# A change to a kernel

A Trainium2 kernel in raw Bass. Each change is traced through the code before it is run; then its result is given, and at the end why.

## The inputs

From the reference program:

~~~python
kernel_name = 'mk_gnn_resnorm_d1_gnn_r8_6ab0a4'
_drawn_inputs = setup_inputs
def setup_inputs(seed: int=0):
    np.random.seed(seed)
    _w = jnp.asarray
    def _rec_inputs():
        import jax
        import jax.numpy as jnp
        _gk = jax.random.key(seed)
        x = -0.0005121 + 1.001 * jax.random.normal(jax.random.fold_in(_gk, 1), (6250, 64), jnp.float32)
        src = jax.random.randint(jax.random.fold_in(_gk, 2), (200000,), 0, 6250, jnp.int32)
        dst = jax.random.randint(jax.random.fold_in(_gk, 3), (200000,), 0, 6250, jnp.int32)
        _o = jnp.argsort(dst, stable=True)
        src = src[_o]
        dst = dst[_o]
        return (x, src, dst)
    x, src, dst = _rec_inputs()
    def _L0_gnn_setup():
        import jax, jax.numpy as jnp
        import numpy as np
        N_NODES = 6250
        N_EDGES = 100000
        IN_CH = 64
        HID = 128
        OUT_CH = 64
        BN_EPS = 1e-05
        key = jax.random.key(seed)
        k = jax.random.split(key, 6)
        x = jax.random.normal(k[0], (N_NODES, IN_CH), dtype=jnp.float32)
        edge_index = jax.random.randint(k[1], (2, N_EDGES), 0, N_NODES, dtype=jnp.int64)
        gamma = jnp.ones((IN_CH,), dtype=jnp.float32)
        beta = jnp.zeros((IN_CH,), dtype=jnp.float32)
        W1 = jax.random.normal(k[2], (2 * IN_CH, HID), dtype=jnp.float32) * 0.05
        b1 = jnp.zeros((HID,), dtype=jnp.float32)
        W2 = jax.random.normal(k[3], (HID, OUT_CH), dtype=jnp.float32) * 0.05
        b2 = jnp.zeros((OUT_CH,), dtype=jnp.float32)
        return {'x': x, 'edge_index': edge_index, 'gamma': gamma, 'beta': beta, 'W1': W1, 'b1': b1, 'W2': W2, 'b2': b2}
    _L0_gnn_all = _L0_gnn_setup()
    _L0_gnn_in = {k: v for k, v in _L0_gnn_all.items() if k in ('gamma', 'beta', 'W1', 'b1', 'W2', 'b2')}
    del _L0_gnn_all
    return {'x': x, 'src': src, 'dst': dst, 'L0_gnn_gamma': _L0_gnn_in['gamma'], 'L0_gnn_beta': _L0_gnn_in['beta'], 'L0_gnn_W1': _L0_gnn_in['W1'], 'L0_gnn_b1': _L0_gnn_in['b1'], 'L0_gnn_W2': _L0_gnn_in['W2'], 'L0_gnn_b2': _L0_gnn_in['b2']}
def setup_inputs(seed=0):
    import zlib
    import numpy as np
    out = dict(_drawn_inputs(seed))
    spreads = {'L0_gnn_gamma': (1.0, 0.2),
     'L0_gnn_beta': (0.0, 0.504),
     'L0_gnn_b1': (0.0, 0.1),
     'L0_gnn_b2': (0.0, 0.1)}
    factors = {}
    for name, (base, spread) in spreads.items():
        noise = np.random.default_rng([zlib.crc32(name.encode()), seed]).standard_normal(out[name].shape)
        drawn = base * np.exp(spread * noise) if base else spread * noise
        out[name] = jnp.asarray(drawn.astype(out[name].dtype))
    for name, factor in factors.items():
        out[name] = (out[name] * factor).astype(out[name].dtype)
    return out
~~~

## The kernel

This version passes the check below. Parts that the changes do not touch are left out, as marked.

~~~python
import concourse.bass as bass
import concourse.mybir as mybir
import numpy as np
from contextlib import ExitStack
def edge_conv_program(nc, x, src, dst, gamma, beta, W1, b1, W2, b2, out):
    f32, i32, bf16 = mybir.dt.float32, mybir.dt.int32, mybir.dt.bfloat16
    ALU, ACT, AX = mybir.AluOpType, mybir.ActivationFunctionType, mybir.AxisListType
    P = 128
    N, C = x.shape
    E = src.shape[0]
    HID = W1.shape[1]
    C1 = C + 1
    TG = 4
    GE = TG * P
    WI = 2
    WE = WI * GE
    SL = 42
    NPC = 3
    SR = SL * NPC
    WB = 7
    NI = -(-E // (2 * WE)) * WI
    NW = -(-(NI // WI) // WB) * WB
    NI = NW * WI
    S = NW * WE
    BASE = (0, E - S)
    TILES = S // P
    SB = 112
    NB = TILES // SB
    PN, TN = P, -(-N // P)
# ... lines 30 to 32 left out
    AG = -(-TH // TG)
    AU = 2 * AG - (TN % 2 if TH % TG == 1 else 0)
# ... lines 35 to 71 stand in the diff
        return sum(16 * TG * sides(gathered[q]) for q in range(g % NX, g + 1, NX))
    keys_dram = nc.dram_tensor("keys_dram", [NW, 2 * WE], bf16, kind="Internal").ap()
    reset_dram = nc.dram_tensor("reset_dram", [NW, 2 * WE], bf16, kind="Internal").ap()
# ... lines 75 to 77 left out
    with ctx:
        def sb(name, shape, dt=f32):
            return ctx.enter_context(nc.sbuf_tensor(name, shape, dt))
        def pb(name, shape, dt=f32):
            return ctx.enter_context(nc.psum_tensor(name, shape, dt))
        def sem(name):
            return ctx.enter_context(nc.semaphore(name))
        ident = sb("ident", [P, P])
        ones = sb("ones", [P, P])
        eps_col = sb("eps_col", [P, 1])
# ... lines 88 to 103 left out
        last_key = sb("last_key", [P, NI, TG, 2])
# ... lines 105 to 109 left out
        in_order = sb("in_order", [1, 1], i32)
# ... lines 111 to 117 stand in the diff
        w_a = sb("w_a", [P, HID])
        w_b = sb("w_b", [P, HID])
        w_ab = sb("w_ab", [P, HID])
        w_xs = sb("w_xs", [P, HID])
        w2 = sb("w2", [HID, C])
        b1c = sb("b1c", [HID, 1])
        bias1 = sb("bias1", [HID, 1])
        b2b = sb("b2b", [P, C])
# ... lines 126 to 128 left out
        oh = sb("oh", [P, NOH, 2 * GE], bf16)
# ... lines 130 to 132 left out
        kb = sb("kb", [P, NS, 2 * WE], bf16)
        rb = sb("rb", [P, NS, WE], bf16)
# ... lines 135 to 141 stand in the diff
        norm = sb("norm", [ROWS, 5, WB])
        best = sb("best", [P, 1 + N])
        pair_ix = sb("pair_ix", [P, 2], i32)
        pair = sb("pair", [P, 2, C])
        dst_row = sb("dst_row", [1, P], i32)
        col_row = sb("col_row", [1, P], i32)
        msg = sb("msg", [C1, P])
# ... lines 149 to 155 left out
        xn = late[:, :].rearrange("p (t c) -> p t c", c=C)
        xn_v = late[:, :].rearrange("p (q a) -> p q a", q=TH)
        xf = late[0:C, 0:2 * P]
# ... lines 159 to 165 stand in the diff
        keys = hid[0:NW, 0, :, :].rearrange("p h e -> p (h e)").bitcast(bf16).rearrange("p (h e) -> p h e", h=2)
        reset = hid[0:NW, 1, :, :].rearrange("p h e -> p (h e)").bitcast(bf16).rearrange("p (h e) -> p h e", h=2)
        step = step_t[0:NW, :, :]
        sums = step_t[:, :, :].rearrange("p h e -> p (h e)")[0:ROWS, 0:WB * C].rearrange("p (w c) -> p w c", c=C)
# ... lines 170 to 175 left out
        src_f = rb[:, :, :].rearrange("p s e -> p (s e)").bitcast(f32)[0:SB, 0:2 * NB * P]\
            .rearrange("p (h b e) -> p h b e", h=2, b=NB)
# ... lines 178 to 200 stand in the diff
        LAST_GROUPS = [(i, h) for i in range(WI) for h in range(2)]
        consts_ready, ones_ready, zeros_ready = sem("consts_ready"), sem("ones_ready"), sem("zeros_ready")
        cols_ready = sem("cols_ready")
        x_hi, x_rest, x_mid, x_lo = sem("x_hi"), sem("x_rest"), sem("x_mid"), sem("x_lo")
# ... lines 205 to 214 left out
        last_r_ready, last_ps, last_ready = sem("last_r_ready"), sem("last_ps"), sem("last_ready")
# ... lines 216 to 224 left out
        rst_in = [sem(f"rst_in{s}") for s in range(NS)]
        aw_in = [sem(f"aw_in{s}") for s in range(NS)]
        xwin_in = sem("xwin_in")
        src_b_in, node_key_ready, node_ps = sem("src_b_in"), sem("node_key_ready"), sem("node_ps")
        oh_ready, segment_ps = sem("oh_ready"), sem("segment_ps")
        distance, onehot_ready, pick_ready = sem("distance"), sem("onehot_ready"), sem("pick_ready")
        x_ps, x_sb = sem("x_ps"), sem("x_sb")
# ... lines 232 to 239 stand in the diff
        g_hid_ps, g_hid_sb, g_msg_ps, g_msg = sem("g_hid_ps"), sem("g_hid_sb"), sem("g_msg_ps"), sem("g_msg")
# ... lines 241 to 258 left out
        def _(sp):
# ... lines 260 to 294 left out
            sp.dma_start(xp_dram[N:N + SL, :], zeros_f[0:SL, :]).then_inc(xp_out, 16)
            sp.wait_ge(src_f_ready, 2)
            load_src(0)
            def load_keys(w):
                s = w % NS
# ... lines 300 to 308 stand in the diff
                sp.wait_ge(a_lo, min(2 * g + 2, AU))
                for p0, p1 in ((0, 112), (112, PN)):
# ... lines 311 to 349 left out
            with sp.If(windowed == 1):
# ... lines 351 to 364 left out
                for w in range(NW):
# ... lines 366 to 368 left out
                    if segment < PICKED and (w + 1) * WI > first_step[segment - 1] - 5:
                        load_src(segment)
# ... lines 371 to 383 stand in the diff
                    sp.wait_ge(g_step, b * 6 + 2)
                    sp.dma_start(xblk[:, :], x[bass.ds(first, P), :]).then_inc(g_x_in, 16)
                    sp.wait_ge(g_y, b + 1)
                    sp.dma_start(out[bass.ds(first, P), :], yblk[:, :]).then_inc(g_out, 16)
# ... lines 388 to 390 left out
        def _(pool):
# ... lines 392 to 417 left out
            with pool.If(windowed == 1):
# ... lines 419 to 425 left out
                pool.wait_ge(y_ready, LB // WB + 1)
# ... lines 427 to 434 stand in the diff
                    pool.wait_ge(rows_in[u], landed(u))
# ... lines 436 to 444 left out
        def _(act):
# ... lines 446 to 469 left out
            act.wait_ge(xt_pads_ready, 4)
# ... lines 471 to 477 stand in the diff
            act.wait_ge(std_in, 1)
            act.activation(bn[:, 2:3], bn[:, 1:2], ACT.Sqrt).then_inc(std_ready, 1)
# ... lines 480 to 497 left out
                split_mid(u)
# ... lines 499 to 505 stand in the diff
                    act.wait_ge(node_ps, m)
                act.activation(node_key, src_b, ACT.Identity, bias=node0[0:PN, :]).then_inc(node_key_ready, 1)
            def window_onehot(k):
                w, i = divmod(k, WI)
# ... lines 510 to 517 stand in the diff
                act.wait_ge(distance, k + 1)
                act.activation(onehot[:, k % 2, :, :], onehot[:, k % 2, :, :], ACT.Relu, bias=ones[0:SR, 0:1],
                               scale=-1.0).then_inc(onehot_ready, 1)
# ... lines 521 to 530 left out
            with act.If(windowed == 1):
# ... lines 532 to 576 stand in the diff
                        take_rows(k - 2)
                    if k + 1 in gathered and k < LAST:
                        take_x(k + 1)
# ... lines 580 to 586 stand in the diff
                        node_keys(segment)
# ... lines 588 to 590 left out
                    if k in ends:
                        norm_square(*ends[k])
# ... lines 593 to 605 stand in the diff
                    act.dma_start(pair_ix[:, 0:1], src[bass.ds(first, P)].rearrange("(p a) -> p a", a=1)).then_inc(g_in, 16)
                    act.dma_start(pair_ix[:, 1:2], dst[bass.ds(first, P)].rearrange("(p a) -> p a", a=1)).then_inc(g_in, 16)
                    act.dma_start(dst_row[:, :], dst[bass.ds(first, P)].rearrange("(a e) -> a e", a=1)).then_inc(g_in, 16)
# ... lines 609 to 623 left out
        def _(dve):
            done = [0]
            def chain(ins):
                done[0] += 1
                ins.then_inc(dve_step, 1)
                dve.wait_ge(dve_step, done[0])
# ... lines 630 to 639 left out
            dve.wait_ge(src_ps, 1)
# ... lines 641 to 647 stand in the diff
            dve.memset(xs[:, 0, :, 1, :], 0.0).then_inc(zeros_ready, 1)
            dve.sem_inc(g_merged, 1)
            dve.wait_ge(consts_ready, 5)
            dve.tensor_scalar(node0[:, :], part_col[:, :], -float(TN), 0.5, ALU.mult, ALU.add).then_inc(cols_ready, 1)
# ... lines 652 to 732 left out
            chain(dve.tensor_scalar(order[:, 4:5], first_f[:, 1, LB - 1:LB], -1.0, float(N - SL), ALU.mult, ALU.add))
            dve.wait_ge(order_ps, 1)
# ... lines 735 to 741 stand in the diff
            chain(dve.tensor_tensor(tail_far[0:ROWS, :], tail_f[0:ROWS, :], ps_tail[:, 1:WB + 1], ALU.is_ge))
            dve.scalar_tensor_tensor(tail_ix[0:ROWS, :], tail_far[0:ROWS, :], FAR, tail_f[0:ROWS, :], ALU.mult, ALU.add).then_inc(tail_ready, 1)
# ... lines 744 to 754 left out
            with dve.If(windowed == 1):
                def take_nodes(m):
                    dve.wait_ge(node_key_ready, m + 1)
                    if m > 0:
                        dve.wait_ge(oh_ready, m * TN)
                    dve.tensor_copy(ps_k[0:PN, :], node_key.bitcast(f32)).then_inc(node_ps, 1)
                    dve.wait_ge(node_ps, m + 1)
# ... lines 762 to 801 stand in the diff
                def norm_var(n, c0, c1):
                    dve.wait_ge(end_sq, n + 1)
                    dve.tensor_reduce(norm[:, 2, c0:c1], y[:, c0:c1, :], AX.X, ALU.add).then_inc(end_step, 1)
                def norm_scale(n, c0, c1):
# ... lines 806 to 882 stand in the diff
                dve.memset(best[0:C, :], SCALE).then_inc(g_msg, 1)
                dve.memset(best[C:C1, :], 0.0).then_inc(g_msg, 1)
                dve.memset(msg[C:C1, :], 1.0).then_inc(g_msg, 1)
                def edge_tile(i, first):
                    dve.wait_ge(g_in, i * 48 + 48)
# ... lines 888 to 894 stand in the diff
                        dve.wait_ge(g_merged, i * P + e + 1)
                        dve.tensor_tensor(best[0:C1, bass.ds(node, 1)], best[0:C1, bass.ds(node, 1)], msg[:, bass.ds(e, 1)],
# ... lines 897 to 920 left out
        def _(pe):
# ... lines 922 to 981 left out
            pe.matmul(ps_tail[64:ROWS, :], ones[0:1, 0:SL], first_f[:, 1, LB:NW + 1], start=True, stop=True).then_inc(tail_ps, 1)
            pe.wait_ge(weights_ready, 2)
            pe.wait_ge(tail_ready, 1)
            pe.wait_ge(ones_ready, 4)
# ... lines 986 to 1016 stand in the diff
                    for t in range(TG):
                        last = pe.transpose(ps_x[:, t * P:(t + 1) * P], xs[:, g % NX, t, :, :].rearrange("p h c -> p (h c)"), ident[:, :])
                    last.then_inc(x_ps, 1)
# ... lines 1020 to 1101 stand in the diff
                    gathered = pe.to_reg(i * 32 + 32)
                    pe.wait_ge(consts_ready, 4)
                    pe.wait_ge(g_pair_in, gathered)
                    for side in range(2):
                        last = pe.transpose(ps_x[0:C, side * P:(side + 1) * P], pair[:, side, :], ident[:, :])
                    last.then_inc(g_x_ps, 1)
                    pe.wait_ge(g_x_sb, i + 1)
# ... lines 1109 to 1115 stand in the diff
                    pe.wait_ge(g_block, b + 1)
                    pe.transpose(ps_acc[:, 0:C1], msg[:, :], ident[0:C1, 0:C1]).then_inc(g_acc_ps, 1)
                node_blocks(pe, node_block)
_INS = ["x", "src", "dst", "L0_gnn_gamma", "L0_gnn_beta", "L0_gnn_W1", "L0_gnn_b1", "L0_gnn_W2", "L0_gnn_b2"]
def kernel(**inputs):
# ... lines 1121 to 1124 left out
    for name in _INS:
        a = np.ascontiguousarray(inputs[name])
        arrays[f"in_{name}"] = a
        args.append(nc.dram_tensor(f"in_{name}", a.shape, mybir.dt.from_np(a.dtype), kind="ExternalInput").ap())
# ... lines 1129 to 1132 left out
~~~

## The check

Each version is built for the chip and then run in the instruction-level simulator with its race detector on. The run must end, and the outputs must be finite and agree with the reference within bounds. A version can fail by a data race, a semaphore race, a deadlock, NaN or inf, wrong values, a read of memory that it has not written, or a refusal by the build. The simulator fills memory that was never written with NaN and refuses most reads of bytes that still belong to an earlier tile.

## Change 1, to the kernel above

~~~diff
--- before.py
+++ after.py
@@ -35,37 +35,43 @@
     AS = 4
     NOH = 14
     AHEAD = 6
-    PICKED = 27
+    PICKED = 24
     REST = 8
     NX = 12
     NS = 4
     LB = NW - WB
-    GROUPS = [(w, w + WB) for w in range(0, LB, WB)] + [(LB, NW - 2), (NW - 2, NW - 1), (NW - 1, NW)]
+    GROUPS = [(w, w + WB) for w in range(0, LB, WB)] + [(LB, NW - 2), (NW - 2, NW)]
     ROWS = 64 + SL
     SCALE = -(2.0 ** 112)
     EPS = 1e-5
     FAR = 1.0e6
     GT = -(-E // P)
-    ND = 8
+    ND = 6
+    NR = 2 * C + 1
+    CUTS = (0, 3, 5, WB)
     assert C == 64 and HID == P and S <= E < 2 * S and TILES == NB * SB and 0 < LR < TN and PN * TN <= N + SL and TN == 2 * TH - 1 and NW <= P
     assert E - S >= 1 and 2 * S - E >= GE and SB % TG == 0
     total = PICKED * TN
-    picked, fill, tiles, taken_at = [], [], 0, []
+    picked, fill, tiles = [], [], 0
     for k in range(NI):
         if tiles == (len(picked) + 1) * TN:
             picked.append(k + 1)
         want = total * max(k - 1, 0) // (NI - REST) - tiles
-        want = max(0, min(want, 8, (len(picked) + 1) * TN - tiles, total - tiles))
-        fill.append([0, want, 0, 0] if k + 1 in picked else [want, 0, 0, 0])
-        for place in range(4):
-            taken_at += [(k, place)] * fill[k][place]
-        tiles += want
+        fill.append(max(0, min(want, 8, (len(picked) + 1) * TN - tiles, total - tiles)))
+        tiles += fill[k]
+    ahead = [min(total, max(sum(fill[0:k + 1]) + AHEAD, min(k + 1, 2) * NOH // 2)) for k in range(NI + 1)]
     gathered = [k for k in range(NI) if k not in picked]
+    sub_of, sub_ends = {}, {}
+    for w in range(NW):
+        a = max(c for c in CUTS if c <= w % WB)
+        sub_of[w] = w % WB - a
+        if w % WB + 1 in CUTS:
+            sub_ends[w * WI + WI + 2] = (a, w % WB + 1)
     ends = {w1 * WI + 2: (n, w0 % WB, w0 % WB + w1 - w0) for n, (w0, w1) in enumerate(GROUPS)}
-    lone = [ends.pop(NI)[0:2], ends.pop(NI + 2)[0:2]]
     LAST = NI - 3
     first_step = [0] + [k + 1 for k in picked]
-    assert len(picked) == PICKED and tiles == total and picked[-1] < LAST and GROUPS[-3][1] * WI + 2 == NI - 2
+    assert len(picked) == PICKED and tiles == total and picked[-1] < LAST and GROUPS[-2][1] * WI + 2 == NI - 2
+    assert all(ahead[k] - NOH <= sum(fill[0:k]) for k in range(NI + 1)) and all(fill[k] == 0 for k in range(2))
     def sides(k):
         return 1 if k == 0 else 2
     def landed(g):
@@ -111,7 +117,7 @@
         tail_ix = sb("tail_ix", [P, WB], i32)
         tail_f = sb("tail_f", [P, WB])
         tail_far = sb("tail_far", [P, WB])
-        xtab = sb("xtab", [P, NPC, TN, C], bf16)
+        xtab = sb("xtab", [P, TN, NPC, C], bf16)
         late = sb("late", [P, 2 * TH * C])
         part = sb("part", [P, C])
         part_sq = sb("part_sq", [P, C])
@@ -135,7 +141,7 @@
         aw = sb("aw", [SR, NS, 2, HID], bf16)
         hid = sb("hid", [HID, 2, 2, GE])
         runmax = sb("runmax", [P, 2, GE])
-        rows = sb("rows", [P, 2, TG * 2, C1])
+        rows = sb("rows", [P, 2, TG, NR])
         xwin = sb("xwin", [ROWS, WB, C])
         bias2 = sb("bias2", [ROWS, WB, C])
         y = sb("y", [ROWS, WB, C])
@@ -159,7 +165,9 @@
         node_key = best[0:PN, 0:GE].bitcast(bf16)
         xg = best[:, GE:3 * GE].rearrange("p (u e) -> p u e", u=2)
         onehot = best[0:SR, 3 * GE:5 * GE].bitcast(bf16).rearrange("p (u h e) -> p u h e", u=2, h=2)
-        pick = best[:, 5 * GE:5 * GE + 2 * TG * 2 * SL].rearrange("p (u n s) -> p u n s", u=2, s=SL)
+        pick = best[:, 5 * GE:7 * GE].rearrange("p (u n s) -> p u n s", u=2, s=64)
+        pick_cols = best[:, 5 * GE:7 * GE].rearrange("p (u t m) -> p u t m", u=2, t=TG)
+        xp = best[:, 7 * GE:9 * GE].rearrange("p (h e) -> p h e", h=2)
         a_st = oh[:, :, :].rearrange("p n e -> p (n e)")[:, 0:2 * AS * TG * NPC * HID]\
             .rearrange("p (s t h w c) -> p s t h w c", s=AS, t=TG, h=2, w=NPC)
         a_rows = a_st[:, :, :, :, :, :].rearrange("p s t h w c -> p s (t h) (w c)")
@@ -178,23 +186,22 @@
         last_r = best[0:NW, 8 * GE:8 * GE + 2 * WE].rearrange("p (h e) -> p h e", h=2)
         ps_x = pb("ps_x", [P, GE])
         ps_h = pb("ps_h", [HID, 2, GE])
-        ps_m = pb("ps_m", [P, GE])
+        ps_mr = pb("ps_mr", [P, GE])
         ps_acc = pb("ps_acc", [P, GE])
-        ps_g = pb("ps_g", [P, GE])
-        ps_r = pb("ps_r", [P, GE])
+        ps_g = pb("ps_g", [P, 2, GE])
         ps_k = pb("ps_k", [P, GE])
-        acc_v = ps_acc[0:ROWS, 0:WB * C1].rearrange("p (w c) -> p w c", c=C1)
         slots_ps = ps_acc[:, GE - SL:GE]
         slots_v = slots_ps.rearrange("p (a n) -> p a n", a=1).to_broadcast([P, TG * 2, SL])
         ps_xt = [ps_x, ps_k]
-        ps_a = [ps_x, ps_m, ps_k, ps_r]
+        ps_a = [ps_x, ps_mr, ps_k, ps_g[:, 1, :]]
         ps_order = ps_acc[0:1, 0:1]
         node_keys_ps = ps_k[0:PN, :].bitcast(bf16)
-        ps_sum = ps_g[:, 0:1]
-        ps_var = ps_g[:, 1:2]
-        ps_bias = ps_g[:, 2:3]
-        ps_slot = ps_m[0:SR, 0:1]
-        ps_tail = ps_m[0:ROWS, 0:WB + 1]
+        ps_sum = ps_g[:, 0, 0:1]
+        ps_var = ps_g[:, 0, 1:2]
+        ps_bias = ps_g[:, 0, 2:3]
+        ps_slot = ps_mr[0:SR, 0:1]
+        ps_tail = ps_mr[0:ROWS, 0:WB + 1]
+        last_keys_ps = ps_acc[:, 0:TG * NW]
         ps_src = [ps_h[:, 0, :], ps_h[:, 1, :]]
         X_PARTS = [(0, 3 * TG), (3 * TG, TH)]
         SRC_GROUPS = [(1, 3), (3, 5), (5, NB)]
@@ -232,8 +239,7 @@
         hid_ps, hid_sb = sem("hid_ps"), sem("hid_sb")
         msg_ps, turn_ps, run_ready = sem("msg_ps"), sem("turn_ps"), sem("run_ready")
         rows_sb = sem("rows_sb")
-        acc_ps, acc_free = sem("acc_ps"), sem("acc_free")
-        lone_step, lone_sq, lone_std = sem("lone_step"), sem("lone_sq"), sem("lone_std")
+        acc_ps, added = sem("acc_ps"), sem("added")
         end_step, end_sq, end_std, xwin_used = sem("end_step"), sem("end_sq"), sem("end_std"), sem("xwin_used")
         y_ready, y_out, tail_out = sem("y_ready"), sem("y_out"), sem("tail_out")
         g_in, g_pair_in, g_x_ps, g_x_sb = sem("g_in"), sem("g_pair_in"), sem("g_x_ps"), sem("g_x_sb")
@@ -300,9 +306,8 @@
                 sp.dma_start(kb[0:SR, s, :], keys_dram[w:w + 1, :].to_broadcast([SR, 2 * WE])).then_inc(key_in[s], 16)
             def load_resets(w):
                 s = w % NS
-                for h in range(2):
-                    sp.dma_start(rb[h * C:(h + 1) * C, s, :],
-                                 reset_dram[w:w + 1, h * WE:(h + 1) * WE].to_broadcast([C, WE])).then_inc(rst_in[s], 16)
+                pair = bass.AP(tensor=reset_dram.tensor, offset=w * 2 * WE, ap=[[WE, 2], [0, C], [1, WE]])
+                sp.dma_start(rb[:, s, :], pair).then_inc(rst_in[s], 16)
             table = a_dram[0:PN * TN, :, :].rearrange("(p t) w c -> p t (w c)", t=TN)
             for g in range(AG):
                 t0, t1 = 2 * g * TG, min(TN, 2 * g * TG + 2 * TG)
@@ -371,13 +376,14 @@
                         segment += 1
                     if w >= WB and w % WB == 1:
                         load_nodes(w // WB)
+                    if w >= WB and w % WB == 2:
                         store_nodes(w // WB - 1)
                 sp.wait_ge(y_out, 32 * LB)
                 sp.wait_ge(tail_out, 16 * WB)
             with sp.Else():
                 sp.wait_ge(xp_out, 16)
                 sp.wait_ge(key_in[0], 16)
-                sp.wait_ge(rst_in[0], 32)
+                sp.wait_ge(rst_in[0], 16)
                 for s in range(AS):
                     sp.wait_ge(a_out[s], 32 * len(range(s, AG, AS)))
                 def node_block(b, first):
@@ -427,8 +433,8 @@
                 pool.wait_ge(y_out, 32 * LB)
                 for p in range(WB - 2):
                     scatter(p)
+                pool.wait_ge(y_ready, len(GROUPS))
                 for p in range(WB - 2, WB):
-                    pool.wait_ge(y_ready, LB // WB + p - WB + 4)
                     scatter(p)
             with pool.Else():
                 for u in range(NX):
@@ -471,7 +477,7 @@
             act.activation(squares, xt, ACT.Square, bias=stat[:, AG + 1:AG + 2], accum_out=stat[:, AG + 2:AG + 3]).then_inc(sq_ready, 1)
             def x_hi_piece(g):
                 t0, t1 = g * TG, min(TN, g * TG + TG)
-                act.activation(xtab[0:PN, 0, t0:t1, :], xn[0:PN, t0:t1, :], ACT.Copy).then_inc(x_hi, 1)
+                act.activation(xtab[0:PN, t0:t1, 0, :], xn[0:PN, t0:t1, :], ACT.Copy).then_inc(x_hi, 1)
             for g in range(4):
                 x_hi_piece(g)
             act.wait_ge(warm, 1)
@@ -499,7 +505,7 @@
             last_v = last_key[:, :, :, :].rearrange("p (w i) t h -> p t w i h", i=WI)
             def last_piece(n, i, h):
                 act.wait_ge(last_ps, n + 1)
-                act.activation(last_v[:, :, :, i, h], ps_r[:, 0:TG * NW].rearrange("p (t w) -> p t w", w=NW), ACT.Copy).then_inc(last_ready, 1)
+                act.activation(last_v[:, :, :, i, h], last_keys_ps.rearrange("p (t w) -> p t w", w=NW), ACT.Copy).then_inc(last_ready, 1)
             def node_keys(m):
                 act.wait_ge(src_b_in, 32 * m + 32)
                 if m > 0:
@@ -510,8 +516,6 @@
                 s = w % NS
                 if i == 0:
                     act.wait_ge(key_in[s], 16 * (w // NS + 1))
-                if k >= 2:
-                    act.wait_ge(hid_ps, k - 1)
                 act.activation(onehot[:, k % 2, :, :],
                                kb[0:SR, s, :].rearrange("p (h e) -> p h e", h=2)[:, :, i * GE:(i + 1) * GE],
                                ACT.Abs, bias=minus_key[0:SR, :]).then_inc(distance, 1)
@@ -532,45 +536,33 @@
                 def x_mid_piece(g):
                     t0, t1 = g * TG, min(TN, g * TG + TG)
                     act.wait_ge(x_rest, g + 1)
-                    act.activation(xtab[0:PN, 1, t0:t1, :], xn[0:PN, t0:t1, :], ACT.Copy).then_inc(x_mid, 1)
+                    act.activation(xtab[0:PN, t0:t1, 1, :], xn[0:PN, t0:t1, :], ACT.Copy).then_inc(x_mid, 1)
                 def norm_square(n, c0, c1):
-                    act.wait_ge(end_step, n * ND + 6)
+                    act.wait_ge(end_step, n * ND + 4)
                     if n > 0:
                         act.wait_ge(y_out, 32 * WB * min(n, LB // WB))
                     act.activation(y[:, c0:c1, :], bias2[:, c0:c1, :], ACT.Square).then_inc(end_sq, 1)
                 def norm_std(n, c0, c1):
-                    act.wait_ge(end_step, n * ND + 7)
+                    act.wait_ge(end_step, n * ND + 5)
                     act.activation(norm[:, 3, c0:c1], norm[:, 2, c0:c1], ACT.Sqrt, bias=eps_col[0:ROWS, :], scale=1.0 / C).then_inc(end_std, 1)
-                act.wait_ge(x_ps, 1)
-                act.activation(xg[:, 0, :], ps_x[:, :], ACT.Copy).then_inc(x_sb, 1)
-                def lone_square(n, c):
-                    act.wait_ge(lone_step, n * 5 + 4)
-                    act.wait_ge(y_out, 32 * LB)
-                    act.activation(y[:, c, :], sums[:, c, :], ACT.Square, bias=norm[:, 1, c:c + 1],
-                                   accum_out=norm[:, 2, c:c + 1]).then_inc(lone_sq, 1)
-                    act.wait_ge(lone_sq, n + 1)
-                    act.activation(norm[:, 3, c:c + 1], norm[:, 2, c:c + 1], ACT.Sqrt, bias=eps_col[0:ROWS, :], scale=1.0 / C).then_inc(lone_std, 1)
+                def take_x(k):
+                    act.wait_ge(x_ps, gathered.index(k) + 1)
+                    act.activation(xg[:, k % 2, :], ps_x[:, :], ACT.Copy).then_inc(x_sb, 1)
+                def take_picked(k):
+                    act.wait_ge(segment_ps, picked.index(k) + 1)
+                    act.activation(xp, ps_g[:, :, :], ACT.Copy).then_inc(x_sb, 1)
                 def take_rows(j):
                     act.wait_ge(turn_ps, j + 1)
-                    act.activation(rows[:, j % 2, :, 0:C], ps_r[:, :].rearrange("p (t c) -> p t c", c=C),
+                    act.activation(rows[:, j % 2, :, 0:2 * C], ps_mr[:, :].rearrange("p (t c) -> p t c", t=TG),
                                    ACT.Copy).then_inc(rows_sb, 1)
-                def take_x(k):
-                    act.wait_ge(x_ps, gathered.index(k) + 1)
-                    if k >= 2:
-                        act.wait_ge(hid_ps, k - 1)
-                    act.activation(xg[:, k % 2, :], ps_x[:, :], ACT.Copy).then_inc(x_sb, 1)
                 def hidden(k):
                     act.wait_ge(hid_ps, k + 1)
-                    if k >= 2:
-                        act.wait_ge(msg_ps, k - 1)
-                    for h in range(2):
-                        act.activation(hid[:, k % 2, h, :], ps_h[:, h, :], ACT.Relu, bias=bias1[:, :]).then_inc(hid_sb, 1)
+                    act.activation(hid[:, k % 2, :, :], ps_h[:, :, :], ACT.Relu, bias=bias1[:, :]).then_inc(hid_sb, 1)
+                take_x(0)
                 segment = 1
                 for k in range(NI - 1):
                     if k + 1 in picked:
-                        act.wait_ge(segment_ps, picked.index(k + 1) + 1)
-                        act.wait_ge(hid_ps, k)
-                        act.activation(xg[:, (k + 1) % 2, :], ps_g[:, :], ACT.Copy).then_inc(x_sb, 1)
+                        take_picked(k + 1)
                     if 1 <= k <= 2:
                         last_piece(2 * k - 1, *LAST_GROUPS[2 * k - 1])
                     if k >= 2:
@@ -580,7 +572,10 @@
                     hidden(k)
                     if k <= 1:
                         last_piece(2 * k, *LAST_GROUPS[2 * k])
-                    window_onehot(k + 1)
+                    if k == 0:
+                        window_onehot(1)
+                    if k + 2 < NI:
+                        window_onehot(k + 2)
                     for g in range(2 * k, min(2 * k + 2, XG)):
                         x_mid_piece(g)
                     if segment < PICKED and k == first_step[segment - 1] + 1:
@@ -593,13 +588,12 @@
                     if k - 1 in ends:
                         norm_std(*ends[k - 1])
                 take_rows(NI - 3)
-                norm_std(*ends[NI - 2])
                 take_rows(NI - 2)
                 take_x(NI - 1)
                 hidden(NI - 1)
-                lone_square(0, lone[0][1])
                 take_rows(NI - 1)
-                lone_square(1, lone[1][1])
+                norm_square(*ends[NI + 2])
+                norm_std(*ends[NI + 2])
             with act.Else():
                 def edge_tile(i, first):
                     act.wait_ge(g_merged, i * P + 1)
@@ -641,7 +635,7 @@
             first_ix = ps_src[0][:, 0:2 * SB].rearrange("p (h q) -> p q h", h=2)
             for q0, q1 in ((0, TG), (TG, SB)):
                 dve.tensor_copy(src_ix[:, 0, q0:q1, :], first_ix[:, q0:q1, :]).then_inc(src_ix_ready, 1)
-            dve.memset(rows[:, :, :, C:C1], 1.0).then_inc(ones_ready, 1)
+            dve.memset(rows[:, :, :, 2 * C:NR], 1.0).then_inc(ones_ready, 1)
             dve.memset(eps_col[:, :], EPS).then_inc(ones_ready, 1)
             dve.memset(runmax[:, 1, GE - 1:GE], SCALE).then_inc(ones_ready, 1)
             dve.memset(xwin[:, :, :], 0.0).then_inc(zeros_ready, 1)
@@ -735,7 +729,6 @@
             chain(dve.tensor_scalar(order[:, 5:6], ps_order, -1.0, None, ALU.mult))
             chain(dve.tensor_reduce(order[:, 6:7], order[:, 1:6], AX.X, ALU.min))
             dve.tensor_scalar(in_order[:, :], order[:, 6:7], 0.0, None, ALU.is_ge).then_inc(flag_ready, 1)
-            chain(dve.memset(ps_acc[:, 0:GE - SL], 0.0))
             chain(dve.tensor_copy(slots_ps, slot_row[:, :]))
             dve.wait_ge(tail_ps, 1)
             chain(dve.tensor_scalar(tail_f[0:ROWS, :], ps_tail[:, 0:WB], slot0[0:ROWS, :], None, ALU.add))
@@ -762,40 +755,37 @@
                 def x_rest_piece(g):
                     t0, t1 = g * TG, min(TN, g * TG + TG)
                     dve.wait_ge(x_hi, g + 1)
-                    dve.tensor_tensor(xn[0:PN, t0:t1, :], xn[0:PN, t0:t1, :], xtab[0:PN, 0, t0:t1, :], ALU.subtract).then_inc(x_rest, 1)
+                    dve.tensor_tensor(xn[0:PN, t0:t1, :], xn[0:PN, t0:t1, :], xtab[0:PN, t0:t1, 0, :], ALU.subtract).then_inc(x_rest, 1)
                 def x_lo_piece(g):
                     t0, t1 = g * TG, min(TN, g * TG + TG)
                     dve.wait_ge(x_mid, g + 1)
-                    dve.tensor_tensor(xtab[0:PN, 2, t0:t1, :], xn[0:PN, t0:t1, :], xtab[0:PN, 1, t0:t1, :], ALU.subtract).then_inc(x_lo, 1)
+                    dve.tensor_tensor(xtab[0:PN, t0:t1, 2, :], xn[0:PN, t0:t1, :], xtab[0:PN, t0:t1, 1, :], ALU.subtract).then_inc(x_lo, 1)
                 def node_onehot(n):
                     if n % TN == 0:
                         take_nodes(n // TN)
-                    if n >= NOH:
-                        step, place = taken_at[n - NOH]
-                        if place == 1:
-                            dve.wait_ge(turn_ps, step - 1)
-                        else:
-                            dve.wait_ge(msg_ps, step if place == 0 else step + 1)
                     dve.tensor_scalar(oh[0:PN, n % NOH, :], node_keys_ps, n % TN + 0.5, None, ALU.is_equal).then_inc(oh_ready, 1)
+                def add_bias(c0, c1):
+                    wn = c1 - c0
+                    acc_v = ps_acc[:, 0:wn * NR].rearrange("p (w c) -> p w c", c=NR)
+                    dve.tensor_tensor(bias2[:, c0:c1, :], acc_v[0:ROWS, :, 2 * C:NR].to_broadcast([ROWS, wn, C]),
+                                      b2b[0:ROWS, :].rearrange("p (a c) -> p a c", a=1).to_broadcast([ROWS, wn, C]),
+                                      ALU.mult).then_inc(added, 1)
+                    subs[0] += 1
+                    dve.wait_ge(added, subs[0] * 3 - 2)
+                    for p0, p1 in ((0, 64), (64, ROWS)):
+                        dve.tensor_tensor(sums[p0:p1, c0:c1, :], acc_v[p0:p1, :, p0:p0 + C], bias2[p0:p1, c0:c1, :], ALU.add).then_inc(added, 1)
                 def norm_sum(n, c0, c1):
                     wn = c1 - c0
-                    dve.wait_ge(acc_ps, n + 1)
-                    dve.tensor_tensor(bias2[:, c0:c1, :], acc_v[:, c0:c1, C:C1].to_broadcast([ROWS, wn, C]),
-                                      b2b[0:ROWS, :].rearrange("p (a c) -> p a c", a=1).to_broadcast([ROWS, wn, C]),
-                                      ALU.mult).then_inc(end_step, 1)
-                    dve.wait_ge(end_step, n * ND + 1)
-                    dve.tensor_tensor(sums[:, c0:c1, :], acc_v[:, c0:c1, 0:C], bias2[:, c0:c1, :], ALU.add).then_inc(end_step, 1)
-                    dve.wait_ge(end_step, n * ND + 2)
-                    dve.sem_inc(acc_free, 1)
+                    dve.wait_ge(added, subs[0] * 3)
                     dve.wait_ge(xwin_in, 32 * WB * min(n + 1, NW // WB))
                     dve.scalar_tensor_tensor(sums[:, c0:c1, :], sums[:, c0:c1, :], 0.0, xwin[:, c0:c1, :], ALU.max, ALU.add)\
                         .then_inc(end_step, 1)
-                    dve.wait_ge(end_step, n * ND + 3)
+                    dve.wait_ge(end_step, n * ND + 1)
                     dve.sem_inc(xwin_used, 1)
                     dve.tensor_reduce(norm[:, 0, c0:c1], sums[:, c0:c1, :], AX.X, ALU.add).then_inc(end_step, 1)
-                    dve.wait_ge(end_step, n * ND + 4)
+                    dve.wait_ge(end_step, n * ND + 2)
                     dve.tensor_scalar(norm[:, 1, c0:c1], norm[:, 0, c0:c1], 1.0 / C, None, ALU.mult).then_inc(end_step, 1)
-                    dve.wait_ge(end_step, n * ND + 5)
+                    dve.wait_ge(end_step, n * ND + 3)
                     dve.tensor_tensor(bias2[:, c0:c1, :], sums[:, c0:c1, :],
                                       norm[:, 1, c0:c1].rearrange("p (w a) -> p w a", a=1).to_broadcast([ROWS, wn, C]),
                                       ALU.subtract).then_inc(end_step, 1)
@@ -806,77 +796,55 @@
                     wn = c1 - c0
                     dve.wait_ge(end_std, n + 1)
                     dve.reciprocal(norm[:, 4, c0:c1], norm[:, 3, c0:c1]).then_inc(end_step, 1)
-                    dve.wait_ge(end_step, n * ND + 8)
+                    dve.wait_ge(end_step, n * ND + 6)
                     dve.tensor_tensor(y[:, c0:c1, :], bias2[:, c0:c1, :],
                                       norm[:, 4, c0:c1].rearrange("p (w a) -> p w a", a=1).to_broadcast([ROWS, wn, C]),
                                       ALU.mult).then_inc(y_ready, 1)
-                def lone_sum(n, group):
-                    g, c = group
-                    dve.wait_ge(acc_ps, g + 1)
-                    dve.scalar_tensor_tensor(sums[:, c, :], b2b[0:ROWS, :], acc_v[:, c, C:C1], acc_v[:, c, 0:C], ALU.mult, ALU.add).then_inc(lone_step, 1)
-                    dve.wait_ge(lone_step, n * 5 + 1)
-                    dve.sem_inc(acc_free, 1)
-                    dve.wait_ge(xwin_in, 32 * NW)
-                    dve.scalar_tensor_tensor(sums[:, c, :], sums[:, c, :], 0.0, xwin[:, c, :], ALU.max, ALU.add).then_inc(lone_step, 1)
-                    dve.wait_ge(lone_step, n * 5 + 2)
-                    dve.tensor_reduce(norm[:, 0, c:c + 1], sums[:, c, :], AX.X, ALU.add).then_inc(lone_step, 1)
-                    dve.wait_ge(lone_step, n * 5 + 3)
-                    dve.tensor_scalar(norm[:, 1, c:c + 1], norm[:, 0, c:c + 1], -1.0 / C, None, ALU.mult).then_inc(lone_step, 1)
-                def lone_scale(n, group):
-                    c = group[1]
-                    dve.wait_ge(lone_std, n + 1)
-                    dve.reciprocal(norm[:, 4, c:c + 1], norm[:, 3, c:c + 1]).then_inc(lone_step, 1)
-                    dve.wait_ge(lone_step, n * 5 + 5)
-                    dve.tensor_scalar(y[:, c, :], sums[:, c, :], norm[:, 1, c:c + 1], norm[:, 4, c:c + 1], ALU.add, ALU.mult).then_inc(y_ready, 1)
-                n = done_pe = 0
-                for k in range(NI + 2):
-                    if k < NI:
-                        done_pe += sum(fill[k])
-                    upto = min(done_pe + AHEAD, total)
-                    j = k - 2
-                    if j >= 0:
-                        w, i = divmod(j, WI)
+                chain(dve.memset(best[:, 5 * GE:7 * GE], 0.0))
+                subs = [0]
+                n = 0
+                for k in range(NI + 3):
+                    upto = ahead[min(k, NI)]
+                    early = max(n, upto - 4)
+                    if k == NI + 2:
+                        dve.wait_ge(acc_ps, 1)
+                    elif k >= 2:
+                        dve.wait_ge(turn_ps, k - 1)
+                    if k in sub_ends:
+                        add_bias(*sub_ends[k])
+                    if 2 <= k <= NI + 1:
+                        if k == 2:
+                            dve.wait_ge(last_ready, len(LAST_GROUPS))
+                        dve.tensor_tensor(pick[:, k % 2, :, 0:SL], slots_v,
+                                          last_key[:, k - 2, :, :].rearrange("p t h -> p (t h)")
+                                          .rearrange("p (n a) -> p n a", a=1).to_broadcast([P, TG * 2, SL]),
+                                          ALU.is_equal).then_inc(pick_ready, 1)
+                    if k - 1 in ends:
+                        norm_var(*ends[k - 1])
+                    if k - 2 in ends:
+                        norm_scale(*ends[k - 2])
+                    for n in range(n, early):
+                        node_onehot(n)
+                    n = early
+                    if 1 <= k <= NI:
+                        w, i = divmod(k - 1, WI)
                         s = w % NS
-                        dve.wait_ge(msg_ps, j + 1)
+                        dve.wait_ge(msg_ps, k)
                         if i == 0:
-                            dve.wait_ge(rst_in[s], 32 * (w // NS + 1))
-                        if j > 0:
-                            dve.wait_ge(run_ready, j)
-                        dve.tensor_tensor_scan(runmax[:, j % 2, :], rb[:, s, i * GE:(i + 1) * GE], ps_m[:, :],
-                                               runmax[:, (j + 1) % 2, GE - 1:GE], ALU.add, ALU.max).then_inc(run_ready, 1)
+                            dve.wait_ge(rst_in[s], 16 * (w // NS + 1))
+                        dve.tensor_tensor_scan(runmax[:, (k - 1) % 2, :], rb[:, s, i * GE:(i + 1) * GE], ps_mr[:, :],
+                                               runmax[:, k % 2, GE - 1:GE], ALU.add, ALU.max).then_inc(run_ready, 1)
                     for g in range(2 * k, min(2 * k + 2, XG)):
                         x_rest_piece(g)
                     for g in range(max(0, 2 * k - 2), min(2 * k, XG)):
                         x_lo_piece(g)
-                    if k - 2 in ends:
-                        norm_scale(*ends[k - 2])
-                    for n in range(n, max(n, upto - 4, done_pe)):
-                        node_onehot(n)
-                    n = max(n, upto - 4, done_pe)
-                    if j >= 0:
-                        if k == NI + 1:
-                            lone_scale(0, lone[0])
-                        if j + 2 < NI:
-                            dve.wait_ge(msg_ps, j + 2)
-                        else:
-                            dve.wait_ge(turn_ps, j + 1)
-                        if j == 0:
-                            dve.wait_ge(last_ready, len(LAST_GROUPS))
-                        dve.tensor_tensor(pick[:, j % 2, :, :], slots_v,
-                                          last_key[:, j, :, :].rearrange("p t h -> p (t h)")
-                                          .rearrange("p (n a) -> p n a", a=1).to_broadcast([P, TG * 2, SL]),
-                                          ALU.is_equal).then_inc(pick_ready, 1)
                     if k in ends:
                         norm_sum(*ends[k])
                     for n in range(n, upto):
                         node_onehot(n)
                     n = upto
-                    if k - 1 in ends:
-                        norm_var(*ends[k - 1])
-                    if k == NI:
-                        lone_sum(0, lone[0])
-                lone_sum(1, lone[1])
-                lone_scale(1, lone[1])
+                norm_var(*ends[NI + 2])
+                norm_scale(*ends[NI + 2])
             with dve.Else():
                 dve.wait_ge(node_key_ready, 1)
                 dve.wait_ge(last_r_ready, 2)
@@ -888,7 +856,7 @@
                     dve.tensor_scalar(col_row[:, :], dst_row[:, :], 1.0, None, ALU.add).then_inc(g_col, 1)
                     dve.wait_ge(g_msg_ps, i + 1)
                     dve.wait_ge(g_col, i + 1)
-                    dve.tensor_copy(msg[0:C, :], ps_m[0:C, 0:P]).then_inc(g_msg, 1)
+                    dve.tensor_copy(msg[0:C, :], ps_mr[0:C, 0:P]).then_inc(g_msg, 1)
                     with dve.Fori(0, P) as e:
                         node = dve.value_load(col_row[0:1, bass.ds(e, 1)], min_val=0, max_val=N)
                         dve.wait_ge(g_msg, i + 4)
@@ -986,31 +954,37 @@
             pe.wait_ge(flag_ready, 1)
             windowed = pe.value_load(in_order[0:1, 0:1], min_val=0, max_val=1)
             with pe.If(windowed == 1):
-                def select(n):
+                def wide(n):
                     t = n % TN
-                    if n < TN and t % TG == 0:
-                        pe.wait_ge(x_lo, t // TG + 1)
-                    pe.wait_ge(oh_ready, n + 1)
-                    for w in range(NPC):
-                        for h in range(2):
-                            last = pe.matmul(ps_g[h * C:(h + 1) * C, :], xtab[0:PN, w, t, :], oh[0:PN, n % NOH, h * GE:(h + 1) * GE],
-                                             start=(t == 0 and w == 0), stop=(t == TN - 1 and w == NPC - 1))
+                    for h in range(2):
+                        last = pe.matmul(ps_g[:, h, :], xtab[0:PN, t, 0:2, :].rearrange("p w c -> p (w c)"),
+                                         oh[0:PN, n % NOH, h * GE:(h + 1) * GE], start=t == 0, stop=t == TN - 1)
                     if t == TN - 1:
                         last.then_inc(segment_ps, 1)
+                def narrow(n):
+                    for h in range(2):
+                        pe.matmul(ps_g[h * C:(h + 1) * C, h, :], xtab[0:PN, n % TN, 2, :],
+                                  oh[0:PN, n % NOH, h * GE:(h + 1) * GE], start=False, stop=False)
+                def select(n, upto):
+                    if n < upto and n % TN == 0:
+                        parts = (wide, narrow)
+                    else:
+                        parts = (narrow, wide)
+                    for m in range(n, upto):
+                        if m < TN and (m % TG == 0 or m == n):
+                            pe.wait_ge(x_lo, m // TG + 1)
+                        pe.wait_ge(oh_ready, m + 1)
+                        parts[0](m)
+                    for m in range(n, upto):
+                        parts[1](m)
                 def last_piece(m, i, h):
                     pe.wait_ge(last_r_ready, h + 1)
                     if m >= 1:
                         pe.wait_ge(last_ready, m)
                     for t in range(TG):
                         e0 = (i * TG + t) * P
-                        last = pe.transpose(ps_r[:, t * NW:(t + 1) * NW], last_r[:, h, e0:e0 + P], ident[0:NW, 0:NW])
+                        last = pe.transpose(last_keys_ps[:, t * NW:(t + 1) * NW], last_r[:, h, e0:e0 + P], ident[0:NW, 0:NW])
                     last.then_inc(last_ps, 1)
-                n = 0
-                def select_some(k, place):
-                    nonlocal n
-                    for _ in range(fill[k][place] if k < NI else 0):
-                        select(n)
-                        n += 1
                 def rows_across(k):
                     g = gathered.index(k)
                     pe.wait_ge(rows_in[g % NX], landed(g))
@@ -1020,82 +994,87 @@
                 pe.wait_ge(zeros_ready, 4)
                 rows_across(0)
                 def messages(j):
-                    pe.wait_ge(hid_sb, 2 * (j + 1))
-                    if j > 0:
-                        pe.wait_ge(run_ready, j)
                     for h in range(2):
-                        last = pe.matmul(ps_m[h * C:(h + 1) * C, :], w2[:, :], hid[:, j % 2, h, :], start=True, stop=True)
+                        last = pe.matmul(ps_mr[h * C:(h + 1) * C, :], w2[:, :], hid[:, j % 2, h, :], start=True, stop=True)
                     last.then_inc(msg_ps, 1)
                 def turn(j):
                     pe.wait_ge(run_ready, j + 1)
-                    if j == 0:
-                        pe.wait_ge(last_ready, len(LAST_GROUPS))
                     for t in range(TG):
-                        last = pe.transpose(ps_r[:, t * P:(t + 1) * P], runmax[:, j % 2, t * P:(t + 1) * P], ident[:, :])
+                        last = pe.transpose(ps_mr[:, t * P:(t + 1) * P], runmax[:, j % 2, t * P:(t + 1) * P], ident[:, :])
                     last.then_inc(turn_ps, 1)
                 def hidden_dst(k):
                     w, i = divmod(k, WI)
                     s = w % NS
-                    pe.wait_ge(onehot_ready, k + 1)
                     if i == 0:
                         pe.wait_ge(aw_in[s], 32 * (w // NS + 1))
                     for h in range(2):
                         pe.matmul(ps_h[:, h, :], aw[:, s, h, :], onehot[:, k % 2, h, :], start=True, stop=False)
                 def hidden_src(k):
-                    pe.wait_ge(x_sb, k + 1)
                     for h in range(2):
-                        last = pe.matmul(ps_h[:, h, :], w_xs[h * C:(h + 1) * C, :], xg[h * C:(h + 1) * C, k % 2, :],
-                                         start=False, stop=True)
+                        if k in picked:
+                            last = pe.matmul(ps_h[:, h, :], w_xs[:, :], xp[:, h, :], start=False, stop=True)
+                        else:
+                            last = pe.matmul(ps_h[:, h, :], w_xs[h * C:(h + 1) * C, :], xg[h * C:(h + 1) * C, k % 2, :],
+                                             start=False, stop=True)
                     last.then_inc(hid_ps, 1)
                 def sums_of(j):
                     w, i = divmod(j, WI)
-                    p = w % WB
-                    pe.wait_ge(rows_sb, j + 1)
+                    q = sub_of[w]
                     pe.wait_ge(pick_ready, j + 1)
-                    group = [g for g, (w0, w1) in enumerate(GROUPS) if w0 <= w < w1][0]
-                    if group > 0 and j == GROUPS[group][0] * WI:
-                        pe.wait_ge(acc_free, group)
                     for t in range(TG):
-                        for h in range(2):
-                            last = pe.matmul(ps_acc[h * 64:h * 64 + SL, p * C1:(p + 1) * C1], pick[:, j % 2, t * 2 + h, :],
-                                             rows[:, j % 2, t * 2 + h, :], start=(i == 0 and t == 0),
-                                             stop=(i == WI - 1 and t == TG - 1))
-                    if j == GROUPS[group][1] * WI - 1:
+                        last = pe.matmul(ps_acc[0:ROWS, q * NR:(q + 1) * NR], pick_cols[:, j % 2, t, 0:ROWS], rows[:, j % 2, t, :],
+                                         start=(i == 0 and t == 0), stop=(i == WI - 1 and t == TG - 1))
+                    if j == NI - 1:
                         last.then_inc(acc_ps, 1)
+                n = 0
                 for k in range(NI - 1):
-                    select_some(k, 0)
-                    if k >= 1:
-                        messages(k - 1)
                     if 1 <= k <= 2:
                         last_piece(2 * k - 1, *LAST_GROUPS[2 * k - 1])
-                    if k + 1 in picked:
-                        pe.wait_ge(x_sb, k + 2)
-                    select_some(k, 1)
                     if k >= 2:
                         turn(k - 2)
-                    pe.wait_ge(x_sb, k + 1)
+                    if k == 0:
+                        pe.wait_ge(x_sb, 1)
+                        pe.wait_ge(onehot_ready, 1)
+                    else:
+                        pe.wait_ge(hid_sb, k)
                     if k + 1 in gathered and k < LAST:
                         rows_across(k + 1)
+                    if k == 1:
+                        pe.wait_ge(onehot_ready, 2)
                     hidden_dst(k)
+                    if k == LAST + 1:
+                        pe.wait_ge(x_sb, k + 1)
                     hidden_src(k)
                     if k <= 1:
                         last_piece(2 * k, *LAST_GROUPS[2 * k])
-                    select_some(k, 2)
+                    if k >= 1:
+                        if k >= 2:
+                            pe.wait_ge(rows_sb, k - 1)
+                        messages(k - 1)
                     if k >= 2:
                         sums_of(k - 2)
-                    select_some(k, 3)
+                    if k + 1 in picked:
+                        pe.wait_ge(x_sb, k + 2)
+                    select(n, n + fill[k])
+                    n += fill[k]
                     if k == LAST:
                         rows_across(k + 1)
+                turn(NI - 3)
+                pe.wait_ge(hid_sb, NI - 1)
+                hidden_dst(NI - 1)
+                pe.wait_ge(rows_sb, NI - 2)
                 messages(NI - 2)
-                turn(NI - 3)
                 sums_of(NI - 3)
                 turn(NI - 2)
+                pe.wait_ge(rows_sb, NI - 1)
                 sums_of(NI - 2)
-                hidden_dst(NI - 1)
                 rows_across(NI - 1)
+                pe.wait_ge(x_sb, NI)
                 hidden_src(NI - 1)
+                pe.wait_ge(hid_sb, NI)
                 messages(NI - 1)
                 turn(NI - 1)
+                pe.wait_ge(rows_sb, NI)
                 sums_of(NI - 1)
             with pe.Else():
                 def edge_tile(i, first):
@@ -1109,7 +1088,7 @@
                     pe.matmul(ps_h[:, 0, 0:P], w_xs[0:C, :], xf[:, 0:P], start=True, stop=False)
                     pe.matmul(ps_h[:, 0, 0:P], w_ab[0:C, :], xf[:, P:2 * P], start=False, stop=True).then_inc(g_hid_ps, 1)
                     pe.wait_ge(g_hid_sb, i + 1)
-                    pe.matmul(ps_m[0:C, 0:P], w2[:, :], hid[:, 0, 0, 0:P], start=True, stop=True).then_inc(g_msg_ps, 1)
+                    pe.matmul(ps_mr[0:C, 0:P], w2[:, :], hid[:, 0, 0, 0:P], start=True, stop=True).then_inc(g_msg_ps, 1)
                 edge_tiles(pe, edge_tile)
                 def node_block(b, first):
                     pe.wait_ge(g_acc_sb, b + 1)
~~~

### Trace

1. Hunks in order.
- Constants: PICKED 27→24, ND 8→6, GROUPS now end `(LB, NW - 2), (NW - 2, NW)`. NR and CUTS are new. `fill` becomes a flat list, `ahead`, `sub_of` and `sub_ends` appear, and `lone` goes.
- `xtab` becomes [P, TN, NPC, C], `rows` becomes [P, 2, TG, NR], `pick` is padded to 64 columns, and `xp` is new in `best[:, 7*GE:9*GE]`.
- PSUM: `ps_m` and `ps_r` merge into `ps_mr`, `ps_g` takes two banks, and `last_keys_ps` lies in `ps_acc`.
- Semaphores: `acc_free` and `lone_*` go; `added` comes.
- SP: one reset DMA replaces two (16 instead of 32), and store_nodes moves one window later. Pool: the last scatters wait for `len(GROUPS)`.
- ACT: several waits go, take_picked writes `xp`, window one-hots run one step earlier, and the tail changes.
- DVE: add_bias is split out, the order inside the loop changes, and the lone path goes.
- PE: wide/narrow select, reordered loop, new tail.

2. Numbers. WE = 1024, so NI = 98·2 = 196, NW = 98, LB = 91 and LAST = 193. GROUPS has 13 groups of seven windows (n = 0..12), then (91, 96) as n = 13 and (96, 98) as n = 14. `ends` has keys w1·2+2: 16, 30, ..., 184, then 194 for n = 13 and 198 for n = 14. The assert `GROUPS[-2][1] * WI + 2 == NI - 2` gives 194 = 194.

3. PSUM space: ps_x 1, ps_h 2, ps_mr 1, ps_acc 1, ps_g 2, ps_k 1, which is 8 banks of 8. It fits.

4. Can messages and turns collide in `ps_mr`? turn(k-2) waits `run_ready` k-1, so the scan has read message k-2. messages(k-1) waits `rows_sb` k-1, so take_rows(k-2) has read the turn. The scan of k-1 waits `msg_ps` k. Every handover in that bank has a wait.

5. Are the ACT waits that were dropped covered? hidden(k) overwrites `hid[k%2]`, which messages(k-2) read. It waits `hid_ps` k+1, raised by hidden_src(k), which PE issues after messages(k-2); the Trainium skill states that matmuls complete in program order. window_onehot(k+2) follows hidden(k), whose `hid_ps` wait covers hidden_dst(k). take_x(k+1) waits for rows_across(k+1), issued after hidden_src(k-1). These close.

6. Does the bank `ps_acc` collide between the DVE read of `slots_v` and PE sums? DVE step k first waits `turn_ps` k-1. PE issues turn(k-2) after sums_of(k-3), and sums_of(k-2) waits `pick_ready` k-1. add_bias for the window ending at j runs at k = j+3, after turn(j+1), hence after sums_of(j). It precedes pick on DVE's FIFO queue. Columns: 3·129 = 387, below GE-SL = 470, so the slots survive.

7. One-hot slots: `ahead[0]` = 7 and `ahead[1]` = 14 = NOH, so nothing is reused before k = 2. From then on, `turn_ps` k-1 implies the selects of step k-1 finished, and the assert bounds `ahead[k] - NOH` by the sum of earlier fills. Selected batches do not cross a segment, since fill is capped at `(len(picked) + 1) * TN - tiles`. `start` at t = 0 comes in wide before narrow, and segment_ps comes from wide last. Sound.

8. Does `xp` overlap live data? It shares 8·GE..9·GE with `last_r`. PE's last reads of `last_r` are in iterations 0 to 2; the first take_picked waits for a whole segment of 49 tiles, later on PE. Aliases on left-out lines cannot be checked.

9. The end_step count per group: max/add 1, reduce 2, mean 3, subtract 4, variance 5, reciprocal 6, so ND = 6 is right. norm_square waits for +4, norm_std for +5 and norm_scale for +6. Each matches.

10. Does each group get its norm_std? In the ACT loop `for k in range(NI - 1)`, k runs 0..194. `if k in ends: norm_square(*ends[k])` meets 194, so n = 13 is squared. `if k - 1 in ends: norm_std(*ends[k - 1])` would need k = 195 for key 194, and the loop ends at 194. The old tail closed this with `norm_std(*ends[NI - 2])`; the diff deletes that line. The new tail holds take_rows(NI-3), take_rows(NI-2), take_x, hidden, take_rows(NI-1), and then norm_square and norm_std only for `ends[NI + 2]`, which is n = 14. The hunk lengths 13 to 12 agree: three lines out, two in. So n = 13 has no norm_std.

11. Consequence. `end_std` reaches 13 from n = 0..12. DVE at k = 195 runs norm_var(13), since `end_sq` 14 was raised. At k = 196, `k - 2 in ends` calls norm_scale(13, 0, 5), whose `dve.wait_ge(end_std, n + 1)` asks for 14. The only increment left is in the ACT tail, after take_rows(195). That waits `turn_ps` 196, from turn(195) on PE, which waits `run_ready` 196. That is the scan of step 195, which DVE issues in k = 196 after norm_scale. The cycle is DVE → ACT → PE → DVE.

12. Could another increment of `end_std` break it? The printed lines give it one source, norm_std, and the calls shown are the loop's and the tail's. Lines 588 to 590 are left out, just before `if k in ends`, at a place where only the segment step and the delayed take_x(LAST+1) are wanted. The old explicit tail call confirms that the loop did not supply n = 13. Even if the wait passed, norm[:, 3, 0:5] would be stale.

13. Remaining places: the SP reset access pattern has two partition groups of 64 from WE-strided DRAM rows, 128 in all, matching `rb[:, s, :]`, and the scan waits for 16 per load. PE's tail, turn(193) through sums_of(195), has its waits in order.

14. Weighing: buffer sharing closes, but the lost norm_std for group 13 stops DVE at step 196 on every schedule, after almost all steps have run. The forecast is a hang with DVE, ACT, PE and then the final stores all waiting.

Verdict before the run: it deadlocks (chance of passing: 3 in 100).

### Result

The version deadlocked.

~~~text
DeadlockException: Deadlock detected!
simulate(): machine quiescent with 21 timeline(s) still parked — deadlock:
  core 0 I-11405: parked on SemWait { wait: SyncWait { sync_type: semaphore, id: 199, ant_name: Some("turn_ps"), wait_mode: sem_ge_imm, wait_value: Some(196), wait_reg: None }, receive_overhead_ns: 8 }
  core 0 I-14261: parked on SemWait { wait: SyncWait { sync_type: semaphore, id: 206, ant_name: Some("end_std"), wait_mode: sem_ge_imm, wait_value: Some(14), wait_reg: None }, receive_overhead_ns: 7 }
  core 0 I-25025: parked on SemWait { wait: SyncWait { sync_type: semaphore, id: 200, ant_name: Some("run_ready"), wait_mode: sem_ge_imm, wait_value: Some(196), wait_reg: None }, receive_overhead_ns: 29 }
[cut]
~~~

## Trying a fix

Step 10 found this fault, and step 11 its cycle. The `end_std` wait for 14 is `norm_scale(13, 0, 5)`; `turn_ps` 196 is ACT's `take_rows(195)`; `run_ready` 196 is PE's `turn(195)`. The list is cut after these. The repair must supply the missing `norm_std(13)` before `take_rows(195)`.

~~~diff
--- before.py
+++ after.py
@@ -589,4 +589,5 @@
                         norm_std(*ends[k - 1])
                 take_rows(NI - 3)
+                norm_std(*ends[NI - 2])
                 take_rows(NI - 2)
                 take_x(NI - 1)
~~~

The restored call waits for `end_step` 83. DVE supplies it at k = 195, needing only `turn_ps` 194 and `end_sq` 14, both reachable by then. `end_std` 14 then frees `norm_scale`, the scan and `turn(195)`; group 14 follows with 15. No space is added. The remaining risk is a race or wrong values that the hang hid, particularly in the reordered tail or behind left-out lines. Chance of passing: 85 in 100.

The patched version passed the check.

The pass confirms that the patched version ends with agreeing outputs; it was not run on a chip. The race and value faults that the forecast allowed for did not appear. The patch cures the fault: one deleted line returns, with its wait and increment, and the rest of the change stays. The printed loop and tail show no other group without its norm_std. No hunk was tested alone, so none is proven separately.

## Why change 1 failed

The rule comes from the code: a wait value needs an increment that does not itself depend on that wait. Before the change, the explicit call in the ACT tail served the group whose square falls in the loop's last trip, and the last two windows had their own lone path. A chip would hang too (not run): the Trainium skill's page on debugging hangs names unsatisfiable semaphore waits as a cause.

The trace in hindsight. The forecast was right. Steps 10 and 11 decided it, and the three waits of the cycle are those in the message. Step 12 rested partly on the left-out lines before `if k in ends`; the message, with `end_std` short of 14, and the pass after the one-line repair settle that doubt. Step 6 is wrong for the last window only: there is no turn(196), and at k = NI + 2 DVE waits instead for `acc_ps` 1, which sums_of(195) raises, so its conclusion holds. Step 8 left aliases on left-out lines open. The patched version's pass shows that the simulator's race detector objects to none of the sharing in steps 4 to 8, which settles nothing about the chip.

To carry over. When a change rewrites the tail of a software-pipelined loop, list for each late group every call the loop's last trip does not reach, and check that each wait value, here `end_std` 14, still has its increment before any wait that depends on it.
